# A change to a kernel

A Trainium2 kernel in raw Bass. Each change is traced through the code before it is run; then its result is given, and at the end why.

## The inputs

The reference program's inputs, by name, type and shape:

~~~text
L0_attn_x: float32 [32, 512, 256]
L0_attn_ln1_w: float32 [256]
L0_attn_ln1_b: float32 [256]
L0_attn_ln2_w: float32 [256]
L0_attn_ln2_b: float32 [256]
L0_attn_q_w: float32 [256, 256]
L0_attn_q_b: float32 [256]
L0_attn_k_w: float32 [256, 256]
L0_attn_k_b: float32 [256]
L0_attn_v_w: float32 [256, 256]
L0_attn_v_b: float32 [256]
L0_attn_o_w: float32 [256, 256]
L0_attn_o_b: float32 [256]
L0_attn_in_proj_w: float32 [256, 1024]
L0_attn_conv_w: float32 [512, 4]
L0_attn_conv_b: float32 [512]
L0_attn_x_proj_w: float32 [512, 48]
L0_attn_dt_w: float32 [16, 512]
L0_attn_dt_b: float32 [512]
L0_attn_A_log: float32 [512, 16]
L0_attn_D_param: float32 [512]
L0_attn_ssm_out_w: float32 [512, 256]
L0_attn_mix_weight: float32 [256]
L0_attn_ffn_w1: float32 [256, 1024]
L0_attn_ffn_b1: float32 [1024]
L0_attn_ffn_w2: float32 [1024, 256]
L0_attn_ffn_b2: float32 [256]
L0_ffn_base_w: float32 [256, 256]
L0_ffn_base_b: float32 [256]
L0_ffn_lora_A: float32 [8, 256, 16]
L0_ffn_lora_B: float32 [8, 16, 256]
L0_ffn_router_w: float32 [8, 256]
L0_ffn_router_b: float32 [8]
L0_c: float32 [32, 256]
L0_wmod: float32 [256, 1536]
~~~

## The kernel

This version passes the check below. Parts that the changes do not touch are left out, as marked.

~~~python
from contextlib import ExitStack
import concourse.bass as bass
from concourse import mybir
ALU = mybir.AluOpType
ACT = mybir.ActivationFunctionType
F32 = mybir.dt.float32
BF16 = mybir.dt.bfloat16
AX_X = mybir.AxisListType.X
B, L, D = 32, 512, 256
P = 128
TB = L // P
KT = D // P
H, HD = 16, 16
G = 4
NG = H // G
DI = 2 * D
J = DI // P
N = 16
R = 16
K_CONV = 4
FF = 4 * D
FT = FF // P
E, LR = 8, 16
EPS = 1e-5
LORA_SCALE = 2.0
JP = 2
UNITS = N * J // JP
SCANS = UNITS * JP
PASSES = J // JP
PASS = SCANS // PASSES
BANKS = 4
DECAYS = 2
DECAY_BANK = [e % DECAYS for e in range(SCANS)]
if DECAYS == 3:
    DECAY_BANK[-1] = 1
RING = 8
BC_SLOTS = 4
POOL_C = [e for e in range(SCANS) if e // JP % 4 == 3]
DVE_C = [e for e in range(SCANS) if e not in POOL_C]
Q_PART = [0, 0, 1, 1, 2, 0]
K_PART = [0, 1, 0, 1, 0, 2]
TERMS = len(Q_PART)
QK_LOADS = 7
QK_SET = [0, 1, 2, 1]
QK_ROWS = TERMS * HD
MASKED = -1e30
HEADS = [1, 1, 2, 4]
STS = sum(G // n for n in HEADS)
class Signal:
    def __init__(self, sem, per):
        self.sem, self.per = sem, per
class Batch:
    def __init__(self, reg, off):
        self.reg, self.off = reg, off
    @property
    def index(self):
        return self.off if self.reg is None else self.reg * 2 + self.off
    def next(self, n=1):
        return Batch(self.reg, self.off + n)
    def at(self, signal, n=None):
        n = signal.per if n is None else n
        fixed = self.off * signal.per + n
        return fixed if self.reg is None else self.reg * (2 * signal.per) + fixed
    def wait(self, engine, signal, n=None):
        engine.wait_ge(signal.sem, self.at(signal, n))
    def wait_last(self, engine, signal, n=None):
        n = signal.per if n is None else n
        if self.reg is None and self.off == 0:
            return
        engine.wait_ge(signal.sem, self.next(-1).at(signal, n))
class Bank:
    def __init__(self):
        self.last = None
    def fill(self, pe, b, freed_by, n, needs=None):
        if self.last is not None:
            before, signal, count = self.last
            if needs is None or signal is not needs[0] or before.off > b.off:
                before.wait(pe, signal, count)
                if needs is not None and signal is needs[0]:
                    needs = None
            elif before.off == b.off:
                needs = signal, max(count, needs[1])
        if needs is not None:
            b.wait(pe, *needs)
        self.last = b, freed_by, n
    def into_loop(self, reg):
        b, signal, n = self.last
        self.last = Batch(reg, b.off), signal, n
        self.entry = b.off, signal, n
    def out_of_loop(self, turns):
        b, signal, n = self.last
        assert self.entry == (b.off - 2, signal, n)
        self.last = Batch(None, b.off + turns - 2), signal, n
def adaln_block(nc: bass.Bass, d, out):
    ctx = ExitStack()
    with ctx:
        def sb(name, shape, dt=F32):
            return ctx.enter_context(nc.sbuf_tensor(name, shape, dt))
        def pb(name):
            return ctx.enter_context(nc.psum_tensor(name, [P, 512], F32))
        def sem(name):
            return ctx.enter_context(nc.semaphore(name))
        def sig(name, per):
            return Signal(sem(name), per)
        def dram(name, shape, dt=F32):
            return nc.dram_tensor(name, shape, dt).ap()
# ... lines 107 to 127 left out
        A = sb("A", [P, J, N])
# ... lines 129 to 135 left out
        f1_b = sb("f1_b", [P, FT])
# ... lines 137 to 142 left out
        scan_in = sb("scan_in", [P, 2, 2, J, L])
# ... lines 144 to 148 left out
        xt = sb("xt", [P, TB, D])
# ... lines 150 to 158 left out
        def stats_tiles(name):
            return (sb(name + "_st", [P, TB, 6]), sb(name + "_mv", [P, TB, 2]), sb(name + "_rs", [P, TB]),
                    sb(name + "_nm", [P, TB]))
        lns = [stats_tiles(f"ln{n}") for n in range(4)]
        REGION = 12544
        region = sb("region", [P, REGION])
        at = [0]
        def view(words, dt=F32):
            v = region[:, at[0]:at[0] + words]
            at[0] += words
            assert at[0] <= REGION
            return v if dt == F32 else v.bitcast(dt)
# ... lines 171 to 181 left out
        xr = view(TB * D).rearrange("p (t f) -> p t f", t=TB)
        mod_g = view(3 * D).rearrange("p (a f) -> p a f", a=3)
        def gT(b):
            return scan_in[:, b.off % 2].rearrange("p a j t -> p (a j) t")
        def ygT(b):
            return dts[:, b.off % 2]
        def nrm(b):
            return us[:, b.off % 2, 0:2].rearrange("p a (t f) -> p (a t) f", f=D)
        def ax(b):
            return us[:, b.off % 2, 2].rearrange("p (t f) -> p t f", t=TB)
        def axT(b):
            return us[:, b.off % 2, 3]
# ... lines 194 to 209 left out
        x1 = sb("x1", [P, TB, D])
# ... lines 211 to 222 left out
        pM = [pb(f"pM{m}") for m in range(BANKS)]
# ... lines 224 to 250 left out
        def product_after(e):
            return (pp_ok, POOL_C.index(e) + 1) if e in POOL_C else (p_ok, DVE_C.index(e) + 1)
        def decay_read_after(e):
            return (s_ok, e + 1) if e in POOL_C else product_after(e)
        z_ps, z_raw, z_ok = sig("z_ps", TB), sig("z_raw", TB), sig("z_ok", 1)
        qks_in = [sig(f"qks_in{s}", QK_SET.count(s) * QK_LOADS * 16) for s in range(3)]
        s_ps, mx_ok = sig("s_ps", 12 * NG), sig("mx_ok", 11 * NG)
        mr_ok, mrow_in = sig("mr_ok", 2 * NG), sig("mrow_in", 32 * NG)
        t_ps, p_exp, pv_ok = sig("t_ps", STS * NG), sig("p_exp", STS * NG), sig("pv_ok", NG * TB)
        o_ev, ot_ps, rd_ok, on_ok = sig("o_ev", NG), sig("ot_ps", NG), sig("rd_ok", NG), sig("on_ok", NG)
        at_ps, at_ok, x1p_in = sig("at_ps", KT), sig("at_ok", KT), sig("x1p_in", 16)
        gated = sig("gated", PASSES * TB // 2)
        yt_ps, yt_ok, so_ps, x1_ok = sig("yt_ps", J), sig("yt_ok", J), sig("so_ps", 2), sig("x1_ok", 2)
        n2, h2_ps, h2_ok, x1b = sig("n2", TB), sig("h2_ps", KT), sig("h2_ok", KT), sig("x1b", 1)
        f1_ps, f1_raw, g_ok = sig("f1_ps", FT), sig("f1_raw", FT), sig("g_ok", 1)
        f2_ps, r_ok = sig("f2_ps", 2), sig("r_ok", 2)
        xr_in, modg_in, modf_in, x2_ok = sig("xr_in", 16), sig("modg_in", 48), sig("modf_in", 16), sig("x2_ok", 2)
        n3, h3_ps, h3_ok = sig("n3", TB), sig("h3_ps", KT), sig("h3_ok", KT)
        rt_ps, rt_c, ex_ok = sig("rt_ps", 1), sig("rt_c", 5), sig("ex_ok", 1)
        rk_ok, kp_ok, wk_ok, es_ok, ew_ok = (sig("rk_ok", 1), sig("kp_ok", TB), sig("wk_ok", 1), sig("es_ok", 2),
                                             sig("ew_ok", 1))
        la_ps, ax_ok, axt_ps, axt_ok = sig("la_ps", 1), sig("ax_ok", 1), sig("axt_ps", 1), sig("axt_ok", 1)
        xb_ok = sig("xb_ok", 1)
        out_ps, o_sum, o_gb, o_fin, out_done = (sig("out_ps", 2), sig("o_sum", 2), sig("o_gb", 1),
                                                sig("o_fin", 1), sig("out_done", 16))
        def scores_after(g, kb, h):
            return g * STS + sum(G // n for n in HEADS[:kb]) + h // HEADS[kb] + 1
        block = ctx.enter_context(nc.Block())
        def drive(eng, order, step, banks=()):
            def turn(b, first, last):
                for name, shift in order:
                    if not (first and shift < 0 or last and shift > 0):
                        step(name, b.next(shift))
            for name, shift in order:
                if shift > 0:
                    step(name, Batch(None, 0))
            for n in range(B):
                turn(Batch(None, n), n == 0, n == B - 1)
            for name, shift in order:
                if shift < 0:
                    step(name, Batch(None, B - 1))
        def parity(b):
            return b.off % 2
        @block.sync
        def _(sp):
            n_loads = [0]
            def load(dst, src):
                n_loads[0] += 1
                sp.dma_start(dst, src).then_inc(w_loaded, 16)
            sp.wait_ge(built, CLEARED)
            sp.dma_start(c_raw[0:B, :], d["c"]).then_inc(c_in, 16)
            sp.dma_start(w_mod, d["wmod"].rearrange("(k p) n -> p k n", p=P)).then_inc(wmod_in, 16)
            sp.dma_start(bb_row, d["base_b"].partition_broadcast(P)).then_inc(bb_in, 16)
            sp.dma_start(xt[:], d["x"][0].rearrange("(t p) f -> p t f", p=P)).then_inc(x_in.sem, 16)
            load(w_in[:], d["in_proj_w"].rearrange("(k p) n -> p k n", p=P))
            load(qk_raw[:, 0], d["q_w"].rearrange("(k p) n -> p k n", p=P))
            load(qk_raw[:, 1], d["k_w"].rearrange("(k p) n -> p k n", p=P))
            load(w_qkv[:, 2], d["v_w"].rearrange("(k p) n -> p k n", p=P))
            load(w_o[:], d["o_w"].rearrange("(k p) n -> p k n", p=P))
            load(w_ssm[:], d["ssm_out_w"].rearrange("(j p) n -> p j n", p=P))
            load(w_f1[:], d["ffn_w1"].rearrange("(k p) n -> p k n", p=P))
            load(w_f2[:], d["ffn_w2"].rearrange("(f p) n -> p f n", p=P))
            load(w_dt[0:R, :], d["dt_w"])
            load(base_raw, d["base_w"].rearrange("(o p) k -> p o k", p=P))
            load(rt_raw[0:E, :], d["router_w"])
# ... lines 316 to 331 left out
            def bc_row(b, k, row):
                slot = k % BC_SLOTS
                before, last = (b, k - BC_SLOTS) if k >= BC_SLOTS else (b.next(-1), k - BC_SLOTS + UNITS)
                if before.reg is not None or before.off >= 0:
                    if row == 0:
                        before.wait(sp, b_ok, last + 1)
                    else:
                        before.wait(sp, *product_after(JP * last + JP - 1))
                sp.dma_start(bc[:, slot, row], bc_d[b.index, k // N, row * N + k % N].partition_broadcast(P))\
                  .then_inc(bc_in[row][slot], 16)
            def step(name, b):
# ... lines 343 to 346 left out
                elif name == "load":
                    b.wait_last(sp, hres_out)
                    sp.dma_start(xt[:], d["x"][b.index].rearrange("(t p) f -> p t f", p=P)).then_inc(x_in.sem, 16)
                    sp.dma_start(mod_a[:].rearrange("p a f -> p (a f)"),
                                 mod_rows[b.index, 0:2 * D].partition_broadcast(P)).then_inc(moda_in.sem, 16)
                elif name == "l1a":
                    b.wait(sp, h_made)
                    sp.dma_start(hres_d[b.index].rearrange("(t p) f -> p t f", p=P), xt[:]).then_inc(hres_out.sem, 16)
                elif name[:2] == "qk":
                    n = int(name[2])
# ... lines 357 to 359 left out
                elif name == "xp":
                    b.wait(sp, xp_ok)
                    sp.dma_start(bc_d[b.index, 0], dbc[R:R + 2 * N, :]).then_inc(bc_out.sem, 16)
                    b.wait_last(sp, t_ps, STS)
                    sp.dma_start(bc_d[b.index, 1], dbc[R:R + 2 * N, :]).then_inc(bc_out.sem, 16)
                elif name[:2] == "ld":
                    g = int(name[2])
# ... lines 367 to 373 left out
                    else:
                        b.wait_last(sp, t_ps, (4 if g == 1 else 3) * STS)
                    q_src, k_src = (qk_d[b.index, op, :, g * G * HD:(g + 1) * G * HD]
                                    .rearrange("c (r h) t -> r c (h t)", h=G) for op in range(2))
                    pair = 2 * HD
                    for part in range(2):
                        sp.dma_start(Qs[s][part * pair:(part + 1) * pair],
                                     q_src[:, part:part + 1].broadcast_to([HD, 2, G * L])).then_inc(qks_in[s].sem, 16)
                        sp.dma_start(Ks[s][part * pair:(part + 1) * pair], k_src[:, 0:2]).then_inc(qks_in[s].sem, 16)
                    sp.dma_start(Qs[s][2 * pair:3 * pair:2], q_src[:, 2]).then_inc(qks_in[s].sem, 16)
# ... lines 384 to 393 left out
                elif name == "x1p":
                    sp.wait_ge(built, CLEARED)
                    b.wait(sp, hres_out)
                    b.wait_last(sp, x2_ok, 1)
                    sp.dma_start(x1[:], hres_d[b.index].rearrange("(t p) f -> p t f", p=P)).then_inc(x1p_in.sem, 16)
                elif name == "xr":
                    sp.wait_ge(built, CLEARED)
                    b.wait_last(sp, o_fin)
                    b.wait(sp, so_ps)
                    sp.dma_start(xr, d["x"][b.index].rearrange("(t p) f -> p t f", p=P)).then_inc(xr_in.sem, 16)
                    for a, col in ((0, 2), (1, 5), (2, 6)):
                        sp.dma_start(mod_g[:, a], mod_rows[b.index, col * D:(col + 1) * D].partition_broadcast(P))\
                          .then_inc(modg_in.sem, 16)
                    if b.reg is None and b.off == 0:
                        sp.wait_ge(cols_stored, 16)
                    sp.dma_start(mod_f[:], mod_cols[b.index]).then_inc(modf_in.sem, 16)
                elif name == "put":
                    b.wait(sp, o_fin)
                    sp.dma_start(out[b.index].rearrange("(t p) f -> p t f", p=P), nrm(b)).then_inc(out_done.sem, 16)
            drive(sp, ORDER["SP"], step)
            sp.wait_ge(out_done.sem, 16 * B)
# ... lines 415 to 419 left out
        def _(pool):
            count = [0]
            def link(ins):
                count[0] += 1
                ins.then_inc(pool_c, 1)
                pool.wait_ge(pool_c, count[0])
            for tile, value in ((c_raw, 0.0), (rt_raw, 0.0), (w_xp[:], 0.0), (w_dt[:], 0.0)):
                nc.gpsimd.memset(tile, value).then_inc(built, 1)
            nc.gpsimd.memset(eps4[:], EPS).then_inc(built, 1)
            nc.gpsimd.memset(mhalf4[:], -0.5).then_inc(built, 1)
# ... lines 430 to 438 left out
            def rstd(b, n):
                _, mvt, rst, nmt = lns[n]
                b.wait(pool, mv[n])
                nc.gpsimd.tensor_tensor(rst[:], mvt[:, :, 1], eps4[:], ALU.add).then_inc(ve[n].sem, 1)
                nc.gpsimd.tensor_tensor(nmt[:], mvt[:, :, 0], mone4[:], ALU.mult).then_inc(nm[n].sem, 1)
                b.wait(pool, ve[n])
                nc.gpsimd.tensor_tensor(rst[:], rst[:], mhalf4[:], ALU.pow).then_inc(rs[n].sem, 1)
                b.wait(pool, rs[n])
                b.wait(pool, nm[n], 1)
                nc.gpsimd.tensor_tensor(nmt[:], nmt[:], rst[:], ALU.mult).then_inc(nm[n].sem, 1)
            def row(ap):
                return ap.unsqueeze(1).broadcast_to([P, TB, D])
            def row_in(b, k, row):
                return Signal(bc_in[row][k % BC_SLOTS], 16 * UNITS // BC_SLOTS), 16 * (k // BC_SLOTS + 1)
            def times_c(b, e):
                slot = state[:, e % RING]
                b.wait(pool, s_ok, e + 1)
                b.wait(pool, *row_in(b, e // JP, 1))
                nc.gpsimd.tensor_tensor(slot, slot, bc[:, e // JP % BC_SLOTS, 1, :], ALU.mult).then_inc(pp_ok.sem, 1)
            def fill_states(b, k):
                e, at_ = k * JP, k * JP % RING
                if e >= RING:
                    b.wait(pool, y_ok, e + JP - RING)
                else:
                    b.wait_last(pool, y_ok, SCANS + e + JP - RING)
                if k % N == 0:
                    b.wait(pool, u_ok, k // N + 1)
                b.wait(pool, *row_in(b, k, 0))
                nc.gpsimd.tensor_tensor(state[:, at_:at_ + JP], us[:, parity(b), k // N * JP:(k // N + 1) * JP, :],
                                        bc[:, k % BC_SLOTS, 0, :].unsqueeze(1).broadcast_to([P, JP, L]),
                                        ALU.mult).then_inc(b_ok.sem, 1)
            def step(name, b):
                if name[:4] == "fill":
# ... lines 472 to 476 left out
                elif name == "l0a":
                    b.wait(pool, n0)
                    b.wait(pool, moda_in)
                    b.wait_last(pool, qk_out[1])
                    nc.gpsimd.tensor_tensor(ht[:], xt[:], row(mod_a[:, 1, :]), ALU.mult).then_inc(h_made.sem, 1)
                elif name == "l0b":
                    b.wait(pool, h_made, 1)
                    nc.gpsimd.tensor_tensor(ht[:], ht[:], row(mod_a[:, 0, :]), ALU.add).then_inc(h_made.sem, 1)
                elif name == "l0c":
                    b.wait(pool, h_made, 2)
                    nc.gpsimd.tensor_tensor(xt[:], ht[:], row(ob_row[:]), ALU.add).then_inc(h_made.sem, 1)
                elif name == "l1s":
                    rstd(b, 1)
                elif name[:2] == "ql":
                    n = int(name[2])
                    b.wait(pool, qk_mid, n + 1)
                    nc.gpsimd.tensor_tensor(qk_parts[n % 2][:, 2], qkf[:], qk_parts[n % 2][:, 1], ALU.subtract)\
                      .then_inc(qk_lo.sem, 1)
                elif name in ("u0", "u1"):
                    par = parity(b)
                    half = slice(int(name[1]) * J // 2, (int(name[1]) + 1) * J // 2)
                    b.wait(pool, dt_ok, int(name[1]) + 1)
                    nc.gpsimd.tensor_tensor(us[:, par, half], dts[:, par, half], xc[:, half], ALU.mult)\
                      .then_inc(u_ok.sem, 1)
                elif name == "l2s":
                    rstd(b, 2)
                elif name == "f1_0":
                    b.wait(pool, n2)
                    nc.gpsimd.tensor_tensor(x1[:], x1[:], row(f2b_row[:]), ALU.add).then_inc(x1b.sem, 1)
                elif name == "x2":
                    b.wait(pool, r_ok)
                    b.wait(pool, modg_in)
                    b.wait(pool, xr_in)
                    nc.gpsimd.tensor_tensor(nrm(b), x1[:], row(mod_g[:, 0, :]), ALU.mult).then_inc(x2_ok.sem, 1)
                elif name == "x2b":
                    b.wait(pool, x2_ok, 1)
                    nc.gpsimd.tensor_tensor(xr, xr, nrm(b), ALU.add).then_inc(x2_ok.sem, 1)
                elif name == "l3s":
                    rstd(b, 3)
                elif name == "route":
                    b.wait(pool, rt_c)
                    nc.gpsimd.tensor_tensor(lgs[:], lg[:], top[:, :, 0:1].broadcast_to([P, TB, E]), ALU.subtract)\
                      .then_inc(rk_ok.sem, 1)
                elif name == "wkeep":
                    b.wait(pool, ex_ok)
                    b.wait(pool, kp_ok)
                    nc.gpsimd.tensor_tensor(ew[:], ew[:], keep[:], ALU.mult).then_inc(wk_ok.sem, 1)
                elif name == "wnorm":
                    b.wait(pool, es_ok)
                    nc.gpsimd.tensor_tensor(ew[:], ew[:], esum[:].unsqueeze(2).broadcast_to([P, TB, E]), ALU.mult)\
                      .then_inc(ew_ok.sem, 1)
                elif name == "xb":
                    b.wait(pool, n3)
                    nc.gpsimd.tensor_tensor(xr, xr, row(mod_g[:, 2, :]), ALU.add).then_inc(xb_ok.sem, 1)
                elif name == "gb":
                    b.wait(pool, o_sum)
                    nc.gpsimd.tensor_tensor(nrm(b), nrm(b), row(mod_g[:, 1, :]), ALU.mult).then_inc(o_gb.sem, 1)
                elif name == "put":
                    b.wait(pool, o_gb)
                    b.wait(pool, xb_ok)
                    nc.gpsimd.tensor_tensor(nrm(b), nrm(b), xr, ALU.add).then_inc(o_fin.sem, 1)
            pool.wait_ge(built, BUILT)
            drive(pool, ORDER["POOL"], step)
        @block.scalar
        def _(act):
            n_loads = [0]
            def load(dst, src):
                n_loads[0] += 1
                act.dma_start(dst, src).then_inc(w_loaded, 16)
            act.wait_ge(c_in, 16)
            act.activation(c_raw, c_raw, ACT.Silu).then_inc(act_c, 1)
            act.wait_ge(built, CLEARED)
            load(conv_w[:], d["conv_w"].rearrange("(j p) k -> p j k", p=P))
            load(alpha, d["mix_weight"].partition_broadcast(P))
            with nc.allow_non_contiguous_dma(reason="small vectors, one element per partition"):
                load(w_xp[:, :, 0:R + 2 * N], d["x_proj_w"].rearrange("(j p) n -> p j n", p=P))
                for k in range(KT):
                    load(w_la[:, k, :].rearrange("p (e r) -> p e r", e=E),
                         d["lora_A"][:, k * P:(k + 1) * P, :].rearrange("e p r -> p e r"))
                load(D_par[:], d["D_param"].rearrange("(j p) -> p j", p=P))
                load(conv_b[:], d["conv_b"].rearrange("(j p) -> p j", p=P))
                load(dt_b[:], d["dt_b"].rearrange("(j p) -> p j", p=P))
                load(f1_b[:], d["ffn_b1"].rearrange("(j p) -> p j", p=P))
                for n, w in enumerate(("w", "b")):
                    load(ln1[:, n], d["ln1_" + w].rearrange("(j p) -> p j", p=P))
# ... lines 562 to 576 left out
            def decay(b, e):
                k = e // JP
                j, n = k // N * JP + e % JP, k % N
                if e % PASS == 0:
                    b.wait(act, dt_ok, e // PASS + 1)
                scanned = (DECAY_BANK + DECAY_BANK[:e])[::-1].index(DECAY_BANK[e])
                if scanned < e:
                    b.wait(act, *decay_read_after(e - 1 - scanned))
                else:
                    b.wait_last(act, *decay_read_after(SCANS + e - 1 - scanned))
                act.activation(pD[DECAY_BANK[e]][:], dts[:, parity(b), j], ACT.Exp,
                               scale=A[:, j, n:n + 1]).then_inc(a_ok.sem, 1)
            def normalise(b, n, dst, src, sig_):
                rst, nmt = lns[n][2:]
                b.wait(act, nm[n])
                for t in range(TB):
                    act.activation(dst[:, t, :], src[:, t, :], ACT.Identity, scale=rst[:, t:t + 1],
                                   bias=nmt[:, t:t + 1]).then_inc(sig_.sem, 1)
            def step(name, b):
                if name[:3] == "dec":
# ... lines 597 to 610 left out
                elif name[:2] == "xt":
# ... lines 612 to 617 left out
                    act.activation(xnT[:, k], pM[bank_of(name)][:], ACT.Identity, scale=ln1[:, 0, k:k + 1],
                                   bias=ln1[:, 1, k:k + 1]).then_inc(xt_ok.sem, 1)
                elif name[:2] == "qk":
                    n = int(name[2])
# ... lines 622 to 626 left out
                    act.activation(qk_parts[n % 2][:, 0], pM[bank_of(name)][:], ACT.Identity,
                                   bias=qkv_b[:, n // 2, n % 2:n % 2 + 1]).then_inc(qk_hi.sem, 1)
                elif name[:2] == "qm":
                    n = int(name[2])
# ... lines 631 to 639 left out
                elif name[:3] in ("xs0", "xs1", "xs2", "xs3"):
# ... lines 641 to 643 left out
                    act.activation(xc[:, j], pM[bank_of(name)][:], ACT.Identity, scale=conv_w[:, j, K_CONV - 1:K_CONV],
                                   bias=conv_b[:, j:j + 1]).then_inc(xs_a.sem, 1)
                elif name == "xsilu":
                    b.wait(act, xs_c)
                    act.activation(xc[:], xc[:], ACT.Silu).then_inc(xc_ok.sem, 1)
                elif name == "xp":
                    b.wait(act, xp_ps)
                    b.wait(act, qk_lo)
                    act.activation(dbc[:], pM[bank_of(name)][:], ACT.Copy).then_inc(xp_ok.sem, 1)
                elif name[:2] == "dt":
                    j = int(name[2])
# ... lines 655 to 664 left out
                elif name in ("z0", "z1", "z2", "z3"):
                    n = int(name[1])
                    b.wait(act, z_ps, n + 1)
                    b.wait_last(act, yt_ps)
                    act.activation(zs[:, n], pM[bank_of(name)][:], ACT.Copy).then_inc(z_raw.sem, 1)
                elif name == "zsilu":
                    b.wait(act, z_raw)
                    act.activation(zs[:], zs[:], ACT.Silu).then_inc(z_ok.sem, 1)
                elif name[:2] == "st":
# ... lines 674 to 676 left out
                    if h == 0:
                        if g * TB + kb >= 2:
                            b.wait(act, pv_ok, g * TB + kb - 1)
                        else:
                            b.wait_last(act, pv_ok, NG * TB + kb - 1)
                    act.activation(probs[kb % 2][:, h:h + heads, 0:n],
                                   pM[bank_of(name)][:, 0:heads * n].rearrange("p (h t) -> p h t", h=heads),
                                   ACT.Exp, scale=HD ** -0.5).then_inc(p_exp.sem, 1)
                elif name[:2] == "mt":
                    g = int(name[2])
                    b.wait(act, s_ps, 12 * g + 12)
                    if g:
                        b.wait(act, mrow_in, 32 * g)
                    else:
                        b.wait_last(act, mrow_in)
                    act.activation(mrow[:, 0], pM[bank_of(name)][0:16, 0:P], ACT.Copy, scale=-1.0).then_inc(mr_ok.sem, 1)
                elif name[:2] == "oe":
                    g = int(name[2])
                    if g:
                        b.wait(act, ot_ps, g)
                    else:
                        b.wait_last(act, o_fin)
                    b.wait(act, pv_ok, (g + 1) * TB)
                    act.activation(oT, pM[bank_of(f"pv{g}_0")][:], ACT.Copy).then_inc(o_ev.sem, 1)
                elif name[:2] == "ot":
                    k = int(name[2])
                    b.wait(act, at_ps, k + 1)
                    act.activation(aoT[:, k], pM[bank_of(name)][:], ACT.Identity, bias=qkv_b[:, 2, k:k + 1])\
                       .then_inc(at_ok.sem, 1)
                elif name[:2] == "yt":
                    j = int(name[2])
                    b.wait(act, yt_ps, j + 1)
                    b.wait_last(act, so_ps)
                    act.activation(ygT(b)[:, j], pM[bank_of(name)][:], ACT.Copy).then_inc(yt_ok.sem, 1)
                elif name[:3] == "h2t":
                    k = int(name[3])
                    b.wait(act, h2_ps, k + 1)
                    act.activation(h2T[:, k], pM[bank_of(name)][:], ACT.Identity, scale=ln2[:, 0, k:k + 1],
                                   bias=ln2[:, 1, k:k + 1]).then_inc(h2_ok.sem, 1)
                elif name[:3] == "f1_":
                    f = int(name[3])
                    b.wait(act, f1_ps, f + 1)
                    act.activation(gT(b)[:, f], pM[bank_of(name)][:], ACT.Identity, bias=f1_b[:, f:f + 1])\
                       .then_inc(f1_raw.sem, 1)
                elif name == "gelu":
                    b.wait(act, f1_raw)
                    act.activation(gT(b), gT(b), ACT.Gelu).then_inc(g_ok.sem, 1)
                elif name[:3] == "h3t":
                    k = int(name[3])
                    b.wait(act, h3_ps, k + 1)
                    b.wait(act, modf_in)
                    act.activation(h2T[:, k], pM[bank_of(name)][:], ACT.Identity, scale=mod_f[:, KT + k:KT + k + 1],
                                   bias=mod_f[:, k:k + 1]).then_inc(h3_ok.sem, 1)
                elif name == "route2":
                    b.wait(act, rk_ok)
                    b.wait(act, kp_ok)
                    act.activation(ew[:], lgs[:], ACT.Exp).then_inc(ex_ok.sem, 1)
                elif name in ("out0", "out1"):
                    n = int(name[3])
                    b.wait(act, out_ps, n + 1)
                    act.activation(nrm(b)[:, 2 * n:2 * n + 2], pM[bank_of(name)][:].rearrange("p (t f) -> p t f", t=2),
                                   ACT.Copy).then_inc(o_sum.sem, 1)
                elif name == "axt":
                    b.wait(act, axt_ps)
                    act.activation(axT(b), pM[bank_of(name)][:], ACT.Copy).then_inc(axt_ok.sem, 1)
            drive(act, ORDER["ACT"], step)
        @block.tensor
        def _(pe):
            pe.wait_ge(built, BUILT)
            pe.wait_ge(act_c, 1)
            n_pe = [0]
            def done(ins, read_by):
                n_pe[0] += 1
                ins.then_inc(pe_c, 1)
                pe.wait_ge(dve_c, read_by)
            for k in range(KT):
                t = pe.transpose(pM[0][:, k * P:(k + 1) * P], c_raw[:, k * P:(k + 1) * P], ident[:])
            done(t, 1)
            pe.wait_ge(wmod_in, 16)
# ... lines 756 to 776 left out
            def next_bank(name, b, freed_by, n, needs=None):
                banks[bank_of(name)].fill(pe, b, freed_by, n, needs)
                return pM[bank_of(name)]
            def y_part(t, jj):
                at_ = t % 2 * JP * P + jj * P
                return pY[t // 2][:, at_:at_ + P]
            def skip_part(b, jp):
                b.wait(pe, xd_ok)
                if jp:
                    b.wait(pe, gated, jp * TB // 2)
                else:
                    b.wait_last(pe, gated)
                for t in range(TB):
                    for jj in range(JP):
                        ins = pe.matmul(y_part(t, jj), xc[:, jp * JP + jj, t * P:(t + 1) * P], ident[:],
                                        is_transpose=True, start=(t % 2 == 0 and jj == 0), stop=False,
                                        skip_group_check=True)
                ins.then_inc(d_done.sem, 1)
            def add(b, e):
                b.wait(pe, *product_after(e))
                for t in range(TB):
                    ins = pe.matmul(y_part(t, e % JP), state[:, e % RING, t * P:(t + 1) * P],
                                    ident[:], is_transpose=True, start=False,
                                    stop=(e % PASS >= PASS - JP), skip_group_check=True)
                ins.then_inc(y_ok.sem, 1)
            def turned(name, src, sig_, b, freed_by, n, needs=None):
                ps = next_bank(name, b, freed_by, n, needs)
                for t in range(TB):
                    ins = pe.transpose(ps[:, t * P:(t + 1) * P], src(t), ident[:])
                ins.then_inc(sig_.sem, 1)
# ... lines 807 to 819 left out
            def step(name, b):
# ... lines 821 to 916 left out
                        tok = slice((2 * n + t) * P, (2 * n + t + 1) * P)
                        for k in range(KT):
                            pe.matmul(ps[:, t * D:(t + 1) * D], aoT[:, k, tok], w_o[:, k, :],
                                      start=(k == 0), stop=False)
                        for j in range(J):
                            ins = pe.matmul(ps[:, t * D:(t + 1) * D], ygT(b)[:, j, tok], w_ssm[:, j, :],
                                            start=False, stop=(j == J - 1))
                    ins.then_inc(so_ps.sem, 1)
                elif name[:3] == "h2t":
                    k = int(name[3])
                    b.wait(pe, n2)
                    turned(name, lambda t: nrm(b)[:, t, k * P:(k + 1) * P], h2_ps, b, h2_ok, k + 1)
                elif name[:3] == "f1_":
                    f = int(name[3])
                    ps = next_bank(name, b, f1_raw, f + 1, (h2_ok, KT))
                    for k in range(KT):
                        ins = pe.matmul(ps[:], w_f1[:, k, f * P:(f + 1) * P], h2T[:, k],
                                        start=(k == 0), stop=(k == KT - 1))
                    ins.then_inc(f1_ps.sem, 1)
                elif name[:3] == "f2_":
                    n = int(name[3])
                    b.wait(pe, g_ok)
                    ps = next_bank(name, b, r_ok, n + 1)
                    for t in range(2):
                        for f in range(FT):
                            ins = pe.matmul(ps[:, t * D:(t + 1) * D], gT(b)[:, f, (2 * n + t) * P:(2 * n + t + 1) * P],
                                            w_f2[:, f, :], start=(f == 0), stop=(f == FT - 1))
                    ins.then_inc(f2_ps.sem, 1)
                elif name[:3] == "h3t":
                    k = int(name[3])
                    b.wait(pe, n3)
                    turned(name, lambda t: nrm(b)[:, t, k * P:(k + 1) * P], h3_ps, b, h3_ok, k + 1)
                elif name == "route":
                    ps = next_bank(name, b, rt_c, 1, (h3_ok, KT))
                    for t in range(TB):
                        for k in range(KT):
                            ins = pe.matmul(ps[:, t * E:(t + 1) * E], h2T[:, k, t * P:(t + 1) * P], w_rt[:, k, :],
                                            start=(k == 0), stop=(k == KT - 1))
                    ins.then_inc(rt_ps.sem, 1)
                elif name == "lora":
                    ps = next_bank(name, b, ax_ok, 1)
                    for t in range(TB):
                        for k in range(KT):
# ... lines 960 to 962 left out
                elif name == "axt":
                    turned(name, lambda t: ax(b)[:, t, :], axt_ps, b, axt_ok, 1, (ax_ok, 1))
                elif name in ("out0", "out1"):
                    n = int(name[3])
                    ps = next_bank(name, b, o_sum, n + 1, (axt_ok, 1))
                    for t in range(2):
# ... lines 969 to 972 left out
                        ins = pe.matmul(ps[:, t * D:(t + 1) * D], axT(b)[:, tok], w_lb[:], start=False, stop=True)
                    ins.then_inc(out_ps.sem, 1)
            drive(pe, ORDER["PE"], step, banks)
        @block.vector
        def _(dve):
            count = [0]
            def link(ins):
                count[0] += 1
                ins.then_inc(dve_c, 1)
                dve.wait_ge(dve_c, count[0])
# ... lines 983 to 1027 left out
            def stats(b, n, src):
                st, mvt = lns[n][:2]
                for t in range(TB):
                    v.bn_stats(st[:, t, :], src[:, t, :]).then_inc(bn[n].sem, 1)
                b.wait(dve, bn[n])
                v.memset(held[:], 0.0)
                for t in range(TB):
                    v.bn_aggr(mvt[:, t, :], st[:, t, :]).then_inc(mv[n].sem, 1)
            def scan(b, e):
                b.wait(dve, a_ok, e + 1)
                b.wait(dve, b_ok, e // JP + 1)
                decay, h = pD[DECAY_BANK[e]][:], state[:, e % RING]
                v.tensor_tensor_scan(h if e in POOL_C else decay, decay, h, 0.0, ALU.mult, ALU.add)\
                 .then_inc(s_ok.sem, 1)
            def times_c(b, e):
                slot = e // JP % BC_SLOTS
                b.wait(dve, s_ok, e + 1)
                b.wait(dve, Signal(bc_in[1][slot], 16 * UNITS // BC_SLOTS), 16 * (e // JP // BC_SLOTS + 1))
                v.tensor_tensor(state[:, e % RING], pD[DECAY_BANK[e]][:], bc[:, slot, 1, :], ALU.mult)\
                 .then_inc(p_ok.sem, 1)
            def step(name, b):
# ... lines 1049 to 1058 left out
                elif name[:2] == "qk":
# ... lines 1060 to 1066 left out
                    v.scalar_tensor_tensor(out=qkf[:], in0=pM[bank_of(name)][:],
                                           scalar=qkv_b[:, n // 2, n % 2:n % 2 + 1], in1=qk_parts[n % 2][:, 0],
                                           op0=ALU.add, op1=ALU.subtract).then_inc(qk_r.sem, 1)
                elif name in ("xs0", "xs1", "xs2", "xs3"):
                    j = int(name[2])
                    b.wait(dve, xs_a, j + 1)
                    for s in range(1, K_CONV):
                        if s > 1:
                            b.wait(dve, xs_c, 3 * j + s - 1)
                        v.scalar_tensor_tensor(
                            out=xc[:, j, s:L], in0=pM[bank_of(name)][:, 0:L - s],
                            scalar=conv_w[:, j, K_CONV - 1 - s:K_CONV - s], in1=xc[:, j, s:L],
                            op0=ALU.mult, op1=ALU.add).then_inc(xs_c.sem, 1)
                elif name[:2] == "mx":
                    g, e = int(name[2]), int(name[4:])
# ... lines 1082 to 1087 left out
                elif name[:2] == "mt":
                    g = int(name[2])
                    pS = pM[bank_of(name)]
                    b.wait(dve, mr_ok, 2 * g + 1)
                    v.scalar_tensor_tensor(out=mrow[:, 1], in0=pS[0:16, 0:P], scalar=-1.0, in1=mrow[:, 0],
                                           op0=ALU.mult, op1=ALU.subtract).then_inc(mr_ok.sem, 1)
                elif name[:2] == "on":
                    g = int(name[2])
                    ps = pM[bank_of(name)][:].rearrange("p (t h r) -> p t h r", t=TB, r=32)
                    b.wait(dve, ot_ps, g + 1)
                    if g:
# ... lines 1099 to 1101 left out
                    v.tensor_tensor(otok[:, :, g * G * HD:(g + 1) * G * HD].rearrange("p t (h r) -> p t h r", r=HD),
                                    ps[:, :, :, 0:HD], rden[:].unsqueeze(3).broadcast_to([P, TB, G, HD]),
                                    ALU.mult).then_inc(on_ok.sem, 1)
                elif name in ("gate0", "gate1"):
                    jp = int(name[4])
                    b.wait(dve, y_ok, (jp + 1) * PASS)
                    b.wait(dve, z_ok)
                    for n in range(TB // 2):
                        z = zs[:, 2 * n:2 * n + 2, jp * JP * P:(jp + 1) * JP * P]
                        v.tensor_tensor(z, z, pY[n][:].rearrange("p (t f) -> p t f", t=2), ALU.mult)\
                         .then_inc(gated.sem, 1)
                elif name[:3] == "sso":
                    n = int(name[3])
                    b.wait(dve, so_ps, n + 1)
                    b.wait(dve, x1p_in)
                    v.tensor_tensor(x1[:, 2 * n:2 * n + 2], x1[:, 2 * n:2 * n + 2],
                                    pM[bank_of(name)][:].rearrange("p (t f) -> p t f", t=2), ALU.add)\
                     .then_inc(x1_ok.sem, 1)
                elif name == "l2s":
                    b.wait(dve, x1_ok)
                    stats(b, 2, x1)
                elif name[:3] == "f2_":
                    n = int(name[3])
                    b.wait(dve, f2_ps, n + 1)
                    b.wait(dve, x1b)
                    v.tensor_tensor(x1[:, 2 * n:2 * n + 2], x1[:, 2 * n:2 * n + 2],
                                    pM[bank_of(name)][:].rearrange("p (t f) -> p t f", t=2), ALU.add)\
                     .then_inc(r_ok.sem, 1)
                elif name == "l3s":
                    b.wait(dve, x2_ok)
                    stats(b, 3, xr)
                elif name == "route":
                    b.wait(dve, rt_ps)
                    v.tensor_tensor(lg[:], pM[bank_of(name)][:, 0:TB * E].rearrange("p (t e) -> p t e", e=E),
                                    rb_row[:].unsqueeze(1).broadcast_to([P, TB, E]), ALU.add)\
                     .then_inc(rt_c.sem, 1)
                    b.wait(dve, rt_c, 1)
                    v.memset(held[:], 0.0)
                    for t in range(TB):
                        v.max(top[:, t, :], lg[:, t, :]).then_inc(rt_c.sem, 1)
                    b.wait(dve, rt_c, 5)
                    for t in range(TB):
                        v.tensor_scalar(keep[:, t, :], lg[:, t, :], top[:, t, 1:2], None, ALU.is_ge).then_inc(kp_ok.sem, 1)
                elif name == "esum":
                    b.wait(dve, wk_ok)
                    v.tensor_reduce(esum[:], ew[:], AX_X, ALU.add).then_inc(es_ok.sem, 1)
                    b.wait(dve, es_ok, 1)
                    v.reciprocal(esum[:], esum[:]).then_inc(es_ok.sem, 1)
                elif name == "lora":
                    b.wait(dve, la_ps)
                    b.wait(dve, ew_ok)
                    v.tensor_tensor(ax(b).rearrange("p t (e r) -> p t e r", e=E),
                                    pM[bank_of(name)][:].rearrange("p (t e r) -> p t e r", t=TB, e=E),
                                    ew[:].unsqueeze(3).broadcast_to([P, TB, E, LR]), ALU.mult)\
                     .then_inc(ax_ok.sem, 1)
            drive(dve, ORDER["DVE"], step)
MAX_FILLS = ([(3, [h]) for h in range(G)] + [(2, [h]) for h in range(G)]
             + [(1, [0, 1]), (1, [2, 3]), (0, [0, 1, 2, 3])])
N_LOADS = 38
ACT_LOADS = 22
CLEARED = 4
BUILT = 11
MODS_READY = 15
MODS_DONE = MODS_READY + 1
DVE_SETUP = MODS_DONE + 13 + BANKS
def parse(text):
    return [(name.lstrip("+-"), {"-": -1, "+": 1}.get(name[0], 0)) for name in text.split()]
ORDER = {engine: parse(text) for engine, text in {
    "SP": """
        -rc21 -ld3 -rb24 -rc24 -rc23 -rc25 -rb26 -mt2 -rb25 qk3 -rb27 -rc26 -rb29 -rc28 xp -rc27 -rb30 -rb28 -mt3
        ld0 -rb31 rb0 -rc29 -rc30 rc0 l1a rb3 ld2 -rc31 rc1 rc2 rb1 rb4 rb2 rc3 rb5 +load rc4 rb8 rc5 rb6 ld1 -xr
        rc6 rb7 rc8 rc9 rc7 rb9 rb11 rb12 rb13 rc10 rb10 rc11 rc14 rc13 mt0 rc12 rb16 rc15 rb14 rc17 rb15 rc16 rb17
        rb18 rc18 rb19 +qk0 +qk1 +qk2 rc20 rb20 mt1 rc19 x1p rb21 rb22 rc22 rb23 -put
    """,
    "POOL": """
        fill7 fill8 +l0s fill9 pc14 pc15 +l0a fill10 +l0b fill11 +l0c fill12 pc22 +l1s fill13 pc23 -x2 -x2b fill14
        -l3s +ql0 fill15 fill16 pc30 -xb +ql1 -route -wkeep fill17 -wnorm pc31 +ql2 fill18 fill19 -gb -put fill20
        fill21 pc38 pc39 fill22 fill23 fill24 +ql3 fill25 pc46 pc47 fill26 fill27 fill28 fill29 pc54 pc55 fill30
        fill31 +u0 +fill0 +u1 pc62 pc63 +fill1 +fill2 +fill3 +fill4 +pc6 +pc7 +fill5 l2s +fill6 f1_0
    """,
    "ACT": """
        dec5 dec6 z0 dec7 dec8 dec9 dec10 dec11 z1 -l2a dec12 z2 -h2t0 -h2t1 dec13 dec14 dec15 -f1_0 -f1_1 -f1_2
        dec16 -f1_3 dec17 +l0a dec18 -f1_4 -f1_5 dec19 dec20 -f1_6 -f1_7 -gelu dec21 mt0 dec22 z3 dec23 dec24 dec25
        zsilu dec26 +l1a dec27 +xt0 +xt1 st0_0_0 +qk0 dec28 st0_0_1 +qm0 st0_0_2 dec29 +xs0 st0_0_3 st0_1_0 -l3a
        st0_1_1 +qk1 dec30 +qm1 dec31 -h3t0 +xs1 -h3t1 dec32 +qk2 dec33 -route2 st0_1_2 st0_1_3 dec34 mt1 +qm2 -axt
        +qk3 dec35 dec36 st0_2_0 -out0 st0_2_2 dec37 -out1 dec38 st0_3_0 st1_0_0 dec39 st1_0_1 st1_0_2 dec40 oe0
        st1_0_3 st1_1_0 st1_1_1 dec41 st1_1_2 st1_1_3 st1_2_0 dec42 dec43 +qm3 st1_2_2 +xs2 +xs3 st1_3_0 dec44 mt2
        dec45 +xsilu dec46 oe1 dec47 +xp st2_0_0 st2_0_1 dec48 st2_0_2 dec49 +dt0 st2_0_3 st2_1_0 dec50 st2_1_1
# ... lines 1190 to 1193 left out
    "PE": """
        mx1_0 mx1_1 add17 add18 add19 -f2_0 -f2_1 mx1_2 +xt0 +xt1 mx1_3 add20 st0_0_0 mx1_4 mx1_5 +qk0 mx1_6 add21
        st0_0_1 +xs0 mx1_7 st0_0_2 mx1_8 add22 st0_0_3 st0_1_0 add23 add24 add25 add26 st0_1_1 +qk1 -h3t0 add27
        -h3t1 +xs1 +qk2 -route add28 mx1_9 mx1_10 st0_1_2 add29 st0_1_3 -lora mt1 +qk3 add30 -axt st0_2_0 pv0_0
        -out0 st0_2_2 add31 mx2_0 -out1 mx2_1 st0_3_0 pv0_1 mx2_2 pv0_2 skip1 st1_0_0 pv0_3 mx2_3 mx2_4 add32 add33
        st1_0_1 mx2_5 st1_0_2 mx2_6 add34 mx2_7 mx2_8 st1_0_3 st1_1_0 st1_1_1 mx2_9 pv1_0 add35 st1_1_2 st1_1_3
        add36 st1_2_0 mx2_10 st1_2_2 st1_3_0 +xs2 pv1_1 add37 +xs3 add38 add39 add40 mt2 add41 add42 add43 pv1_2
# ... lines 1201 to 1223 left out
PLACE = {}
PLACE.update((name, 0) for name in """
    xt1 mx1_5 st0_0_1 mx1_7 st0_0_3 st0_1_1 h3t0 qk2 qk3 out1 mx2_2 mx2_4 st1_0_2 mx2_7 st1_1_3 mx2_10 xs2 mx3_1
    mx3_2 mx3_3 mx3_5 dt0 st2_1_0 st2_1_2 st2_1_3 pv2_0 mx0_0 v0 ot1 yt0 yt3 sso0 mx0_6 mx0_7 f1_1 f1_4 f1_7 z3
""".split())
PLACE.update((name, 1) for name in """
    f2_1 mx1_3 qk0 mx1_8 st0_1_0 qk1 st0_1_2 lora st0_2_0 st0_2_2 st0_3_0 mx2_3 mx2_5 mx2_8 st1_1_1 st1_1_2
    st1_2_2 xs3 on0 st2_0_1 st2_0_3 st2_1_1 mx3_10 st2_3_0 dt3 st3_1_1 pv3_0 v1 mx0_4 yt2 z1 h2t0 f1_2 f1_6 mt0
""".split())
PLACE.update((name, 2) for name in """
    mx1_1 xt0 mx1_4 xs0 xs1 mx1_9 st0_1_3 mt1 pv0_0 st1_1_0 pv1_0 mx3_4 mx3_6 mx3_8 dt1 mt3 st2_2_0 st3_0_1
    st3_0_3 st3_1_0 on2 mx0_3 st3_1_3 st3_2_0 st3_3_0 on3 ot0 yt1 z2 mx0_8 f1_3 mx0_9
""".split())
PLACE.update((name, 3) for name in """
    mx1_0 f2_0 mx1_2 st0_0_0 mx1_6 st0_0_2 h3t1 route mx1_10 axt out0 mx2_0 mx2_1 st1_0_0 st1_0_1 mx2_6 st1_0_3
    mx2_9 st1_2_0 st1_3_0 mt2 mx3_0 xp st2_0_0 st2_0_2 mx3_7 mx3_9 dt2 st2_2_2 st3_0_0 st3_0_2 on1 mx0_1 mx0_2
    st3_1_2 st3_2_2 z0 sso1 mx0_5 h2t1 f1_0 f1_5 mx0_10
""".split())
def bank_of(name):
    return PLACE[name]
_INS = ["x", "ln1_w", "ln1_b", "ln2_w", "ln2_b", "q_w", "q_b", "k_w", "k_b", "v_w", "v_b", "o_w", "o_b",
        "in_proj_w", "conv_w", "conv_b", "x_proj_w", "dt_w", "dt_b", "A_log", "D_param", "ssm_out_w",
        "mix_weight", "ffn_w1", "ffn_b1", "ffn_w2", "ffn_b2"]
_INS = {**{n: "L0_attn_" + n for n in _INS},
        **{n: "L0_ffn_" + n for n in ("base_w", "base_b", "lora_A", "lora_B", "router_w", "router_b")},
        "c": "L0_c", "wmod": "L0_wmod"}
def kernel(**inputs):
# ... lines 1251 to 1256 left out
    for name, full in _INS.items():
        a = _np.ascontiguousarray(inputs[full])
        arrays[f"in_{name}_dram"] = a
        args[name] = nc.dram_tensor(f"in_{name}_dram", a.shape, _mybir.dt.from_np(a.dtype), kind="ExternalInput").ap()
    out = nc.dram_tensor("out_dram", (B, L, D), _mybir.dt.float32, kind="ExternalOutput").ap()
# ... lines 1262 to 1265 left out
~~~

## The check

Each version is built for the chip and then run in the instruction-level simulator with its race detector on. The run must end, and the outputs must be finite and agree with the reference within bounds. A version can fail by a data race, a semaphore race, a deadlock, NaN or inf, wrong values, a read of memory that it has not written, or a refusal by the build. The simulator fills memory that was never written with NaN and refuses most reads of bytes that still belong to an earlier tile. The race detector takes semaphore waits and drains, with what follows from them, as order. Queue order serves between TensorE's matmuls and transposes, except in the row-tile case below; on another engine it does not order a compute instruction's write after an earlier compute instruction's read, whatever the distance. It also counts as data races, when nothing orders them, two engines on one PSUM bank and 32-partition quadrant, reads included; two matmuls from different row tiles of one tiling mode into one bank and quadrant; and two Pool instructions in which different Q7 cores both read or both write the same 16 partitions, the cores being counted from each operand's start partition. A wait on an engine's compute instruction covers its earlier compute instructions. Most reads of SBUF or PSUM bytes last written under another tensor's name are refused, padding included.

## Change 1, to the kernel above

~~~diff
--- before.py
+++ after.py
@@ -271,6 +271,7 @@
                                              sig("ew_ok", 1))
         la_ps, ax_ok, axt_ps, axt_ok = sig("la_ps", 1), sig("ax_ok", 1), sig("axt_ps", 1), sig("axt_ok", 1)
         xb_ok = sig("xb_ok", 1)
+        x2_half, o_half = sem("x2_half"), sem("o_half")
         out_ps, o_sum, o_gb, o_fin, out_done = (sig("out_ps", 2), sig("o_sum", 2), sig("o_gb", 1),
                                                 sig("o_fin", 1), sig("out_done", 16))
         def scores_after(g, kb, h):
@@ -291,6 +292,12 @@
                     step(name, Batch(None, B - 1))
         def parity(b):
             return b.off % 2
+        def is_last(b):
+            return b.index == B - 1
+        def half_of(tile, n):
+            return tile[:, 2 * n:2 * n + 2]
+        def half_row(ap):
+            return ap.unsqueeze(1).broadcast_to([P, 2, D])
         @block.sync
         def _(sp):
             n_loads = [0]
@@ -503,11 +510,15 @@
                 elif name == "f1_0":
                     b.wait(pool, n2)
                     nc.gpsimd.tensor_tensor(x1[:], x1[:], row(f2b_row[:]), ALU.add).then_inc(x1b.sem, 1)
+                elif name == "x2" and is_last(b):
+                    pass
                 elif name == "x2":
                     b.wait(pool, r_ok)
                     b.wait(pool, modg_in)
                     b.wait(pool, xr_in)
                     nc.gpsimd.tensor_tensor(nrm(b), x1[:], row(mod_g[:, 0, :]), ALU.mult).then_inc(x2_ok.sem, 1)
+                elif name == "x2b" and is_last(b):
+                    pass
                 elif name == "x2b":
                     b.wait(pool, x2_ok, 1)
                     nc.gpsimd.tensor_tensor(xr, xr, nrm(b), ALU.add).then_inc(x2_ok.sem, 1)
@@ -528,9 +539,13 @@
                 elif name == "xb":
                     b.wait(pool, n3)
                     nc.gpsimd.tensor_tensor(xr, xr, row(mod_g[:, 2, :]), ALU.add).then_inc(xb_ok.sem, 1)
+                elif name == "gb" and is_last(b):
+                    pass
                 elif name == "gb":
                     b.wait(pool, o_sum)
                     nc.gpsimd.tensor_tensor(nrm(b), nrm(b), row(mod_g[:, 1, :]), ALU.mult).then_inc(o_gb.sem, 1)
+                elif name == "put" and is_last(b):
+                    pass
                 elif name == "put":
                     b.wait(pool, o_gb)
                     b.wait(pool, xb_ok)
@@ -716,8 +731,10 @@
                 elif name[:3] == "f1_":
                     f = int(name[3])
                     b.wait(act, f1_ps, f + 1)
-                    act.activation(gT(b)[:, f], pM[bank_of(name)][:], ACT.Identity, bias=f1_b[:, f:f + 1])\
-                       .then_inc(f1_raw.sem, 1)
+                    act.activation(gT(b)[:, f], pM[bank_of(name)][:], ACT.Gelu if is_last(b) else ACT.Identity,
+                                   bias=f1_b[:, f:f + 1]).then_inc(f1_raw.sem, 1)
+                elif name == "gelu" and is_last(b):
+                    pass
                 elif name == "gelu":
                     b.wait(act, f1_raw)
                     act.activation(gT(b), gT(b), ACT.Gelu).then_inc(g_ok.sem, 1)
@@ -731,6 +748,8 @@
                     b.wait(act, rk_ok)
                     b.wait(act, kp_ok)
                     act.activation(ew[:], lgs[:], ACT.Exp).then_inc(ex_ok.sem, 1)
+                elif name in ("out0", "out1") and is_last(b):
+                    pass
                 elif name in ("out0", "out1"):
                     n = int(name[3])
                     b.wait(act, out_ps, n + 1)
@@ -935,7 +954,10 @@
                     ins.then_inc(f1_ps.sem, 1)
                 elif name[:3] == "f2_":
                     n = int(name[3])
-                    b.wait(pe, g_ok)
+                    if is_last(b):
+                        b.wait(pe, f1_raw)
+                    else:
+                        b.wait(pe, g_ok)
                     ps = next_bank(name, b, r_ok, n + 1)
                     for t in range(2):
                         for f in range(FT):
@@ -1127,6 +1149,15 @@
                     v.tensor_tensor(x1[:, 2 * n:2 * n + 2], x1[:, 2 * n:2 * n + 2],
                                     pM[bank_of(name)][:].rearrange("p (t f) -> p t f", t=2), ALU.add)\
                      .then_inc(r_ok.sem, 1)
+                    if is_last(b):
+                        b.wait(dve, modg_in)
+                        b.wait(dve, r_ok, n + 1)
+                        v.tensor_tensor(half_of(xt, n), half_of(x1, n), half_row(mod_g[:, 0, :]), ALU.mult)\
+                         .then_inc(x2_half, 1)
+                        b.wait(dve, xr_in)
+                        dve.wait_ge(x2_half, n + 1)
+                        v.tensor_tensor(half_of(xr, n), half_of(xr, n), half_of(xt, n), ALU.add)\
+                         .then_inc(x2_ok.sem, 1)
                 elif name == "l3s":
                     b.wait(dve, x2_ok)
                     stats(b, 3, xr)
@@ -1154,6 +1185,15 @@
                                     pM[bank_of(name)][:].rearrange("p (t e r) -> p t e r", t=TB, e=E),
                                     ew[:].unsqueeze(3).broadcast_to([P, TB, E, LR]), ALU.mult)\
                      .then_inc(ax_ok.sem, 1)
+                    if is_last(b):
+                        b.wait(dve, xb_ok)
+                        for n in range(2):
+                            b.wait(dve, out_ps, n + 1)
+                            v.tensor_tensor(half_of(nrm(b), n), pM[bank_of(f"out{n}")][:].rearrange("p (t f) -> p t f", t=2),
+                                            half_row(mod_g[:, 1, :]), ALU.mult).then_inc(o_half, 1)
+                            dve.wait_ge(o_half, n + 1)
+                            ins = v.tensor_tensor(half_of(nrm(b), n), half_of(nrm(b), n), half_of(xr, n), ALU.add)
+                        ins.then_inc(o_fin.sem, 1)
             drive(dve, ORDER["DVE"], step)
 MAX_FILLS = ([(3, [h]) for h in range(G)] + [(2, [h]) for h in range(G)]
              + [(1, [0, 1]), (1, [2, 3]), (0, [0, 1, 2, 3])])
~~~

### Trace

1. Hunks in order.
   - Two plain semaphores, `x2_half` and `o_half`, are added.
   - Helpers `is_last` (index 31), `half_of` (token tiles 2n..2n+1) and `half_row` ([P, 2, D]) are added.
   - Pool: `x2`, `x2b`, `gb` and `put` become empty for batch 31. `xb` stays.
   - ACT: `f1_` applies Gelu directly for batch 31, and `gelu`, `out0`, `out1` become empty.
   - PE: `f2_` waits on `f1_raw` instead of `g_ok`.
   - DVE `f2_`: adds x1*mod_g[0] into `xt`, then xr += xt, raising `x2_half` and `x2_ok`.
   - DVE `lora`: adds out*mod_g[1] from banks 3 and 0 into `nrm`, then += xr, raising `o_half` and `o_fin`.

2. Does `is_last` select one batch consistently? `drive` builds only `Batch(None, n)`, so `index` equals `off`. Entries of shift -1 run batch 31 after the loop; shift 0 entries run it in turn 31; shift +1 entries run it in turn 30. The same number is seen on each engine, so skipped and replacing work match.

3. Gelu fusion. Before: gT = Identity(ps + f1_b), then Gelu in place. After: func(in + bias) with Gelu, the same value. Eight `f1_raw` increments still occur, total 256. PE waits `b.wait(pe, f1_raw)`, 31*8 + 8 = 256, so all eight slices are written before `f2_0` reads them. `g_ok` stays at 31; its one printed wait for batch 31 is the branch replaced here.

4. Bytes of gT. With `scan_in` [P,2,2,J,L], `gT(b)` has eight slices. By the helper shapes, `ygT` lies in `dts` and `nrm`, `ax`, `axT` lie in `us`, so `nrm` very likely shares gT slices (the view lines for `dts` and `us` are left out). Does the new DVE work write `nrm` while `f2_1` still reads gT? The half-0 product goes to `half_of(xt, n)`, not to `nrm`, so no. The next writer of `nrm` is ACT's third normalise: it waits `nm[3]`, from Pool, which waited `mv[3]`, from DVE after `x2_ok` 64 and therefore after `f2_ps` 2 for the batch. Both f2 groups are then complete.

5. Is `xt` free at batch 31? Its own allocation is `xt = sb("xt", ...)`. Its writers are the load and Pool `l0c`; its printed reader besides Pool is the `hres_d` DMA. That DMA raises `hres_out`; `x1p` does `b.wait(sp, hres_out)` and raises `x1p_in`; DVE `sso` waits `x1p_in` before f2. DVE's own stats are followed by `b.wait(dve, bn[n])`. ACT work on the first normalise precedes the f1 and f2 steps that `f2_ps` covers. There is no batch 32 load. The region is written before it is read: the multiply fills half n, and `dve.wait_ge(x2_half, n + 1)` (1, then 2) orders the add.

6. Inputs of the new f2 work. x1 half n is written by the add raising `r_ok`; `b.wait(dve, r_ok, n + 1)` asks 63 then 64, so it is complete. `modg_in` (32*48) and `xr_in` (32*16) precede the reads of `mod_g` and `xr`. Shapes are all [P, 2, D]; operands are SBUF, starting at partition 0, so the quadrant caution for two-input Vector instructions does not apply.

7. Can DVE hang on `xr_in`? SP `-xr` of batch 31 waits `o_fin` of batch 30 (31) and `so_ps`. `o_fin` 31 comes from Pool `put` for batch 30, untouched, in turn 31. Earlier SP entries in that pass (`-rc31`, `-rb31`, `-mt2`) need fills, products and row maxima of batch 31, not f2. The DVE order list is left out, but PE places f2 at shift -1.

8. `x2_ok` has two incrementers now: Pool to 62, then DVE for 63 and 64. DVE waited 62 in `l3s` of batch 30, so Pool's increments precede. `x1p` of batch 31 asks 30*2 + 1 = 61. Batch 31 `l3s` asks 64, which exactly the two half adds reach. No ambiguity there.

9. Waits lost with Pool `x2` and `x2b`: `r_ok`, `modg_in`, `xr_in`, `x2_ok`. Pool `xb` still reads `mod_g[:, 2, :]` and rewrites `xr`. It waits `n3`, which follows ACT, Pool rstd, DVE `mv`, and thus DVE's waits on `modg_in`, `xr_in` and `x2_ok`. The chain supplies the lost order, and `n3` in full also covers ACT's reads of xr.

10. Output in `lora`. Is there a cycle? DVE issues the `ax` product raising `ax_ok` first, then waits `xb_ok` and `out_ps`. PE `axt` needs only `ax_ok` and the route bank's `rt_c`; ACT `axt` needs `axt_ps`; `out0` and `out1` need `axt_ok`. Pool `xb` precedes `route`, `wkeep` and `wnorm`, and needs only `n3`. Nothing in that path needs a DVE instruction after `ax_ok`.

11. Banks: `out0` is bank 3 and `out1` bank 0. DVE reads bank 3 after `out_ps` 63 while PE may write bank 0, a different bank; bank 0 is read after 64. The Trainium skill's PSUM page makes access by two engines to the same bank and 32-partition quadrant at the same time an error. ACT's earlier reads there (`axt` in bank 3, `h3t0` in bank 0) precede `out_ps` through `axt_ok` and `h3_ok`. `out0` leaves `o_sum` as the bank's release, never raised for batch 31. Would a later fill hang? Among printed PE entries, nothing of shift -1 follows `-out1`; part of that list is left out.

12. `nrm` at the end: PE's h3t reads finish before `out_ps`, and ACT's writes before `xb_ok`. DVE writes half n, waits `o_half` n + 1, adds xr in place. VectorE takes one PSUM input and one SBUF input here, legal, with an SBUF output. The formula before the change was copy, times mod_g[1], plus xr: the same result.

13. `o_fin` is raised once, on the half-1 add, reaching 32. Does it cover the half-0 add? Under the stated check, a wait on an engine's compute instruction covers its earlier compute instructions. Pool's 31st increment precedes DVE's, because `-xr` waited 31 and DVE waited `xr_in`. SP `put` asks 32 and then reads `nrm`. `o_gb` has no remaining printed waiter for this batch, since Pool `put` is skipped.

14. Weighing. No fault emerged. The riskiest new access is writing `xt` from DVE, closed by `b.wait(sp, hres_out)` through `x1p_in`; next is the unraised `o_sum` as a bank release, harmless if `out0` and `out1` end their banks' use. The forecast is that the version will pass, with residual doubt from the left-out order lists.

Verdict before the run: it passes the check (chance of passing: 87 in 100).

### Result

The version passed the check.

## Why change 1 passed

A near version failed with a data race:

~~~text
RaceCondition: Single-core race (core 0)
WRITE(scan_in) without proper synchronization with prior op READ(scan_in) which is PE instruction #25695, but this WRITE is only synchronized with PE instructions through #25690.
Prior Instruction I-61894 :  PE Matmult out=[dt.float32@pM1_set:[[512, 128], [1, 256]]] in=[dt.float32@w_f2_set+1024:[[2048, 128], [1, 256]], dt.float32@scan_in_set+6400:[[8192, 128], [1, 128]]] start_tensor_calc=False stop_tensor_calc=False tile_size=(128, 128) tile_position=(0, 0) 
[cut]
~~~

From that version to this one:

~~~diff
--- before.py
+++ after.py
@@ -1153,9 +1153,9 @@
                         b.wait(dve, modg_in)
                         b.wait(dve, r_ok, n + 1)
-                        v.tensor_tensor(half_of(nrm(b), n), half_of(x1, n), half_row(mod_g[:, 0, :]), ALU.mult)\
+                        v.tensor_tensor(half_of(xt, n), half_of(x1, n), half_row(mod_g[:, 0, :]), ALU.mult)\
                          .then_inc(x2_half, 1)
                         b.wait(dve, xr_in)
                         dve.wait_ge(x2_half, n + 1)
-                        v.tensor_tensor(half_of(xr, n), half_of(xr, n), half_of(nrm(b), n), ALU.add)\
+                        v.tensor_tensor(half_of(xr, n), half_of(xr, n), half_of(xt, n), ALU.add)\
                          .then_inc(x2_ok.sem, 1)
                 elif name == "l3s":
~~~

The easiest place to break was the scratch for the half-wise `x1 * mod_g[0]` product in DVE `f2_`. The code's rule is that, once `gT(b)` is filled, a write to `nrm(b)` must follow every `f2_` matmul reading `gT(b)`: both lie in `scan_in`, as the near run's message confirms.

At n = 0, DVE has waited only for `f2_ps` 1 of the batch, that is `f2_0`. The near version then wrote `half_of(nrm(b), 0)`. The message names a PE read at `scan_in_set+6400`, writing `pM1`, the bank of `f2_1`. 6400 = 4096 (odd parity) + 2304, and 2304 = 4*512 + 256: slice f = 4, token tile 2, the first tile of `f2_1`. The write was ordered only through #25690, five before #25695; that fits the end of `f2_0`, counting one id per matmul (likely).

This version writes `half_of(xt, n)`, a separate allocation whose last printed reader, the DMA into `hres_d`, is known to be done through `hres_out`, `x1p` and `x1p_in`. After the f1 and f2 steps, `nrm` is next written after `x2_ok` 64, hence after both f2 groups. In the kernel before the change, Pool's full `b.wait(pool, r_ok)` gave that protection.

On a chip. No chip run of this version is shown, and a pass in the simulator leaves that open.

The trace in hindsight. The forecast was right. Step 4 decided it: it asked whether DVE writes `nrm` while `f2_1` reads gT, which is the near version's fault, and closed it with `half_of(xt, n)`. One slip there: "ACT's third normalise" is the one on `lns[3]`, the fourth of four sets; the chain it gives holds. Step 5's list of the writers of `xt` very likely misses ACT's first normalise, whose lines are left out: Pool `l0a` waits `n0` before it reads `xt`. That write comes before `l0c`, so the step's conclusion stands. Step 4's overlap was a guess because the view lines are left out; the message settles it. Steps 7 and 11 rested on partly unseen orders; the pass settles for this check that DVE does not hang on `xr_in` and that the unraised `o_sum` releases block no fill.

To carry over. When work that waited for a whole signal is split to start after its first half, check each buffer the first half writes, through its aliases, against matmuls of the second half that still read it.
